# A change to a kernel

A Trainium2 kernel in raw Bass. Each change is traced through the code before it is run; then its result is given, and at the end why.

## The inputs

From the reference program:

~~~python
kernel_name = 'mk_hybrid_d1_jaxref_r8_621e21'
~~~

The reference program's inputs, by name, type and shape:

~~~text
L0_attn_a_q: float32 [4, 1024, 128]
L0_attn_a_w_qs: float32 [128, 1024]
L0_attn_a_w_ks: float32 [128, 1024]
L0_attn_a_w_vs: float32 [128, 1024]
L0_attn_a_w_rel_pos_k: float32 [192, 1024]
L0_attn_a_rel_embed_bias: float32 [1, 8, 1, 128]
L0_attn_a_rel_pos_bias: float32 [1, 8, 1, 128]
L0_attn_a_w_out: float32 [1024, 128]
L0_attn_a_b_out: float32 [128]
L0_attn_b_Wq: float32 [128, 128]
L0_attn_b_bq: float32 [128]
L0_attn_b_Wk: float32 [128, 8]
L0_attn_b_bk: float32 [8]
L0_attn_b_Wv: float32 [128, 8]
L0_attn_b_bv: float32 [8]
L0_attn_b_Wo: float32 [128, 128]
L0_attn_b_bo: float32 [128]
L0_ffn_Wg: float32 [8, 128]
L0_ffn_W1: float32 [8, 512, 128]
L0_ffn_b1: float32 [8, 512]
L0_ffn_Wo: float32 [128, 256]
L0_ffn_bo: float32 [128]
~~~

## The kernel

This version passes the check below. Parts that the changes do not touch are left out, as marked.

~~~python
import math
from contextlib import ExitStack
import numpy as np
import concourse.bass as bass
from concourse import mybir
from concourse.alu_op_type import AluOpType as ALU
F32 = mybir.dt.float32
F32R = mybir.dt.float32r
U32 = mybir.dt.uint32
ACT = mybir.ActivationFunctionType
AX = mybir.AxisListType.X
B, L, D = 4, 1024, 128
NT = B * L // 128
H, DK = 8, 128
NF = 96
E, FH = 8, 256
HB, DB = 16, 8
EPS_LN = 1e-5
# ... lines 19 to 25 stand in the diff
NQ = NTI // 4
NFT, NFL = 75, 64
NDUP = 128 - NFT
NFB = NFT + NFL - NDUP
NHC = B * H
# ... lines 31 to 45 stand in the diff
    return lambda b, bank: [("ln_stats", p, b), ("ln_total", p, b), ("ln_scale", p, b, 0), ("ln_turn", p, b, 0, bank),
                            ("ln_scale", p, b, 1), ("ln_turn", p, b, 1, bank)]
def gates(g, b):
    return [(u, g, b) for u in ("gt_logits", "gt_best", "gt_place", "gt_share", "gt_combine")]
# ... lines 50 to 110 left out
def plan_f(f):
    p = []
    side = splits(2 * f + 1)(B - 1, 7) + gates(f, B - 1) + ([] if f else [("b_prepare",)])
# ... lines 114 to 126 left out
    return p + [("f_merge", f, NT - 1), ("f_fin", f, NT - 1), ("f_proj", f, NT - 1)] + side
def spread(many, few, start=0):
    r, at = list(many[:start]), 0
    rest = many[start:]
    for i, m in enumerate(rest):
        r.append(m)
        upto = len(few) * (i + 1) // len(rest)
        r += few[at:upto]
        at = upto
# ... lines 136 to 150 stand in the diff
        m = prepare(n + 1)[:AHEAD]
        k = AHEAD // 3
# ... lines 153 to 160 stand in the diff
        r, prev = [], []
        price, pw = [], 0
# ... lines 163 to 170 stand in the diff
                    prev.append(("b_norm", b, g, ch))
        return r, prev, price
    out = first(0) + prepare(0) + chain(0)
    late, tail = splits(2)(B - 1, 7) + [("xb_bias", b) for b in range(B)], []
# ... lines 175 to 184 stand in the diff
        side = spread(side, late, 9) if side else late
        late = [("b_norm2", b, g, 1)]
        if g == 3:
            late += [(u, b, half) for half in range(2) for u in ("b_out", "b_out2")]
        if g == 0 and b:
            late += splits(3)(b - 1, 7) + gates(1, b - 1)
        total, goal, done, spent = sum(price), sum(cost(u) for u in side), 0, 0
# ... lines 192 to 203 stand in the diff
    return e.matmul(out, ll, rh, start=False, stop=True)
def over(ap, *pairs):
    return bass.AP(ap.tensor, ap.offset, [ap.ap[0], *[list(q) for q in pairs]])
class Program:
    def __init__(self, nc, dram):
        self.nc, self.dr = nc, dram
        self.ctx = ExitStack()
        with self.ctx as ctx:
            self.S = {n: ctx.enter_context(nc.semaphore(n)) for n in SIGNALS}
            self.d_x = [ctx.enter_context(nc.semaphore(f"d_x{b}")) for b in range(B)]
# ... lines 214 to 227 left out
    def memory(self):
        nc = self.nc
        keep = lambda n, s, d=F32: self.ctx.enter_context(nc.sbuf_tensor(n, s, d))
        self.ps = self.ctx.enter_context(nc.psum_tensor("ps", [128, 8, 512], F32))
        self.x = keep("x", [128, NT, 128])
        self.ident, self.maskq = keep("ident", [128, 128]), keep("maskq", [128, 512])
        self.iota, self.lowmask = keep("iota", [128, E]), keep("lowmask", [128, 2])
        self.xh, self.xl = keep("p_xh", [128, B * L], F32R), keep("p_xl", [128, B * L], F32R)
# ... lines 236 to 245 left out
        with ExitStack() as c:
            sb = lambda n, s, d=F32: c.enter_context(nc.sbuf_tensor("a_" + n, s, d))
# ... lines 248 to 262 left out
            self.bias = sb("bias", [128, 2, H])
# ... lines 264 to 270 left out
        sb = lambda n, s, d=F32: self.ctx.enter_context(nc.sbuf_tensor("r_" + n, s, d))
        self.Wh, self.Wl = sb("Wh", [128, E, 512], F32R), sb("Wl", [128, E, 512], F32R)
        self.oh, self.ol = sb("oh", [128, 2, 128], F32R), sb("ol", [128, 2, 128], F32R)
        self.fbo = sb("bo", [128, 128])
        self.y, self.yk = sb("y", [128, 2, 512]), sb("yk", [128, 2, 512])
        self.sig = self.y[:, :, :].rearrange("p a (c n) -> p (a c) n", c=2)
        self.gt = self.yk[:, :, :].rearrange("p a (c n) -> p (a c) n", c=2)
        self.acc, self.acc2 = sb("acc", [128, 2, FH]), sb("acc2", [128, 2, FH])
        self.ost = self.acc[:, 0, :].rearrange("p (k d) -> p k d", k=2)
        self.th, self.tl = sb("th", [128, 2, FH], F32R), sb("tl", [128, 2, FH], F32R)
        self.bwh, self.bwl = sb("wh", [128, 6, 128], F32R), sb("wl", [128, 6, 128], F32R)
# ... lines 282 to 294 stand in the diff
        with ExitStack() as c:
            self.w1st, self.w1r = (c.enter_context(nc.sbuf_tensor(n, [128, E, 512], F32)) for n in ("wst", "wr"))
        self.Q = sb("Q", [128, 2, 4, L], F32R)
    def sync(self, e):
        S, dr = self.S, self.dr
        xin = dr["q"].rearrange("(n p) d -> p n d", p=128)
        def weight_loads(h):
            hs = slice(128 * h, 128 * h + 128)
# ... lines 303 to 306 left out
        def bottom_row(out, name, sem, cs):
            v = dr[name][:, cs]
            e.dma_start(out[0:127, :], bass.AP(v.tensor, v.offset, [[0, 127], [1, cs.stop - cs.start]])).then_inc(sem, 16)
# ... lines 310 to 312 left out
        e.dma_start(self.bias[:, :, :], dr["bias_a"].rearrange("d (a h) -> d a h", a=2)).then_inc(S["d_bias"], 16)
# ... lines 314 to 319 left out
        e.dma_start(self.lowmask[:, :], dr["low"]).then_inc(S["d_low"], 16)
# ... lines 321 to 375 left out
        for b in range(B):
            e.wait_ge(S["f_out"], NT + 8 * b + 8)
            e.dma_start(xo[:, 8 * b:8 * b + 8, :], self.x[:, 8 * b:8 * b + 8, :]).then_inc(S["d_out"], 16)
        e.wait_ge(S["d_out"], 16 * B)
    def first_attention_done(self, e):
        S = self.S
        e.wait_ge(S["x_add"], NQ)
        e.wait_ge(S["g_done"], B - 1)
        e.wait_ge(S["out_mm"], NQ)
        e.wait_ge(S["g_mm"], B - 1)
        e.wait_ge(S["g_exp"], B - 1)
        for t in range(NTI - 4, NTI):
            e.wait_ge(self.d_rout[t % 4], 16 * (t // 4 + 1))
    def gpsimd(self, e):
        S = self.S
        cond = dict(pattern=[[-1, 128]], channel_multiplier=1, base=0)
        e.memset(self.ident[:, :], 0.0).then_inc(S["const"], 1)
        e.memset(self.maskq[:, :], 0.0).then_inc(S["const"], 1)
        e.wait_ge(S["const"], 2)
        e.affine_select(out=self.ident[:, :], in_=self.ident[:, :], compare_op=ALU.not_equal, fill=1.0,
                        **cond).then_inc(S["const"], 1)
        e.affine_select(out=self.maskq[:, 384:512], in_=self.maskq[:, 384:512], compare_op=ALU.is_ge, fill=NEG,
                        **cond).then_inc(S["const"], 1)
        e.iota(self.iota[:, :], pattern=[[1, E]], base=0, channel_multiplier=0,
               allow_small_or_imprecise_dtypes=True).then_inc(S["const"], 1)
        self.first_attention_done(e)
# ... lines 402 to 408 stand in the diff
                    n, k = u[2], u[3]
                    i, m = E * n + k, NT * f + n
                    s, at = n % 2, (3, 5, 6, 7).index(k)
                    e.wait_ge(S["f_gate"], 256 * f + i + 1)
                    if at:
                        e.wait_ge(S["pool_acc"], 4 * m + at)
                    e.tensor_tensor(self.acc2[:, s, :], self.acc2[:, s, :], self.gt[:, i % 4, :],
                                    ALU.add).then_inc(S["pool_acc"], 1)
            if f:
                break
# ... lines 419 to 431 stand in the diff
        self.tensor_attention_a(e)
        self.tensor_ffn(e, 0)
        self.tensor_attention_b(e)
        self.tensor_ffn(e, 1)
    def tensor_side(self, e, u):
        S, ps, free = self.S, self.ps, self.bank_free
        if u[0] == "ln_turn":
            _, p, b, half, bank = u
            n = 2 * ln_rank(p, b) + half + 1
            if n == 1:
                e.wait_ge(S["const"], 3)
# ... lines 443 to 449 left out
        elif u[0] == "gt_logits":
# ... lines 451 to 456 left out
            for k in range(8):
                cs = slice(L * b + 128 * k, L * b + 128 * k + 128)
# ... lines 459 to 461 left out
    def tensor_attention_a(self, e):
        S, ps, free = self.S, self.ps, self.bank_free
        xh, xl, ident = self.xh, self.xl, self.ident
        for u in self.plans[0]:
# ... lines 466 to 478 left out
            elif u[0] in ("u", "g"):
                qd, bank = u[1], u[-1]
                hc, half = qd // 2, qd % 2
                b, slot = hc // H, hc % 3
# ... lines 483 to 501 left out
            elif u[0] == "r":
                _, t, k = u
                I, qd, s = t % 8, t // 4, t // 4 % 2
# ... lines 505 to 521 left out
            elif u[0] == "s":
# ... lines 523 to 532 left out
                for k in range(2):
                    cs = slice(L * b + 512 * k, L * b + 512 * k + 512)
# ... lines 535 to 546 left out
            elif u[0] == "pv":
                _, qd, j = u
                slot, b = (8 * qd + j) % 3, qd // 16
# ... lines 550 to 559 left out
            elif u[0] == "out":
                _, qd, bank = u
                slot = qd // 2 % 3
                e.wait_ge(S["o_lo"], qd + 1)
                e.wait_ge(*free[bank])
                for k in range(4):
                    cs = slice(128 * k, 128 * k + 128)
# ... lines 567 to 570 left out
        free[6] = S["o_lo"], NQ
    def tensor_ffn(self, e, f):
        S, ps, free = self.S, self.ps, self.bank_free
        if f == 0:
            self.first_attention_done(e)
        for u in self.plans[1 + 2 * f]:
            if u[0] == "f":
                _, _, n, k = u
                i = E * n + k
                b, hb, cs = n // 8, ps[:, i % 4, :], slice(128 * n, 128 * n + 128)
# ... lines 581 to 601 left out
            elif u[0] == "f_proj":
                n = u[2]
                m, s, yb = NT * f + n, n % 2, ps[:, 6, 0:128]
                e.wait_ge(S["f_tlo"], m + 1)
                if m == 0:
                    e.wait_ge(S["wo_lo"], 1)
                e.wait_ge(*free[6])
                for k in range(2):
                    cs = slice(128 * k, 128 * k + 128)
                    e.matmul(yb, self.th[:, s, cs], self.oh[:, k, :], start=k == 0, stop=False)
                    e.matmul(yb, self.th[:, s, cs], self.ol[:, k, :], start=False, stop=False)
                    i = e.matmul(yb, self.tl[:, s, cs], self.oh[:, k, :], start=False, stop=k == 1)
                i.then_inc(S["f_proj"], 1)
                free[6] = S["f_out"], m + 1
            else:
                self.tensor_side(e, u)
    def tensor_attention_b(self, e):
        S, ps, free = self.S, self.ps, self.bank_free
        xh, xl, ident = self.xh, self.xl, self.ident
        nin = nmax = nst = nsh = ndiag = 0
# ... lines 622 to 681 stand in the diff
                off = max(0, 128 * (J - 4 * ch))
                got, masked = group_masks[b, g, ch, J]
                e.wait_ge(S["b_exp"], got)
                if J >= 4 * ch:
                    e.wait_ge(S["b_masked"], masked)
                if g == 0 and J == 4 * ch + 3:
                    e.wait_ge(S["b_vals"], b + 1)
                if J == 4 * ch + 3:
# ... lines 690 to 724 stand in the diff
        self.scalar_attention_a(e)
        self.scalar_ffn(e, 0)
        self.scalar_attention_b(e)
        self.scalar_ffn(e, 1)
    def scalar_side(self, e, u):
        S, ps = self.S, self.ps
# ... lines 731 to 733 left out
        elif u[0] == "ln_turn":
            _, p, b, half, bank = u
            cs = slice(L * b + 512 * half, L * b + 512 * half + 512)
            e.wait_ge(S["ln_t"], 2 * ln_rank(p, b) + half + 1)
            e.activation(self.xh[:, cs], ps[:, bank, :], ACT.Copy).then_inc(S["xn_hi"], 1)
            if p == 0:
                if b >= 2:
                    e.wait_ge(S["pv_mm"], 128 * (b - 1))
                e.activation(self.nath[:, b % 2, 4 * half:4 * half + 4, :], self.xn[:, :, :], ACT.Copy).then_inc(S["nat_hi"], 1)
        elif u[0] == "gt_place":
# ... lines 744 to 746 left out
            e.activation(self.pv2[:, :, :], self.pv2[:, :, :], ACT.Exp).then_inc(S["g_exp"], 1)
    def scalar_weights(self, e, h):
        S = self.S
# ... lines 750 to 753 left out
    def scalar_attention_a(self, e):
        S, ps = self.S, self.ps
        e.wait_ge(S["wg_diff"], 1)
        e.activation(self.wgh[:, :], self.wgs[:, :], ACT.Copy).then_inc(S["wg_hi"], 1)
        for u in self.plans[0]:
# ... lines 759 to 772 left out
            elif u[0] == "u":
                _, qd, side, bank = u
# ... lines 775 to 787 left out
            elif u[0] == "exp":
# ... lines 789 to 793 left out
                e.activation(w, w, ACT.Exp, bias=self.nm[:, t % 8:t % 8 + 1], scale=-1.0,
                             accum_out=self.ls[:, t % 16:t % 16 + 1]).then_inc(S["p_exp"], 1)
            elif u[0] == "t":
# ... lines 797 to 800 left out
                e.activation(self.Ph[:, n % 3, :], ps[:, 4 + n % 2, :], ACT.Copy).then_inc(S["p_hi"], 1)
            elif u[0] == "pv" and u[2] == 7:
# ... lines 803 to 806 left out
                e.activation(self.osh[:, :], ps[:, 6, :], ACT.Copy).then_inc(S["o_hi"], 1)
    def scalar_ffn(self, e, f):
        S, ps = self.S, self.ps
        if f == 0:
            self.first_attention_done(e)
            for k in range(E):
                if k % 2 == 0:
                    e.wait_ge(S["w1_even"], k // 2 + 1)
                else:
                    e.wait_ge(S["w1_odd"], k // 2 + 1)
                e.activation(self.Wh[:, k, :], self.w1st[:, k, :], ACT.Copy).then_inc(S["w1_hi"], 1)
            e.wait_ge(S["d_wo"], 16)
            e.activation(self.oh[:, :, :], self.ost, ACT.Copy).then_inc(S["wo_hi"], 1)
        for u in self.plans[1 + 2 * f]:
            if u[0] == "f":
# ... lines 822 to 838 stand in the diff
            else:
                self.scalar_side(e, u)
    def scalar_attention_b(self, e):
        S, ps = self.S, self.ps
# ... lines 843 to 880 stand in the diff
                if 4 * b + g:
# ... lines 882 to 890 stand in the diff
        self.steps = 0
        self.vector_attention_a(e)
# ... lines 893 to 898 left out
    def vector_side(self, e, u):
        S, ps, x = self.S, self.ps, self.x
        if u[0] == "ln_stats":
# ... lines 902 to 906 left out
            elif p == 2:
                e.wait_ge(S["f_out"], 8 * b + 8)
            else:
                e.wait_ge(S["b_out"], 2 * b + 2)
# ... lines 911 to 939 left out
        elif u[0] == "ln_turn":
            _, p, b, half, bank = u
            cs = slice(L * b + 512 * half, L * b + 512 * half + 512)
# ... lines 943 to 1004 left out
        S = self.S
# ... lines 1006 to 1031 left out
    def vector_attention_a(self, e):
        S, ps, x = self.S, self.ps, self.x
# ... lines 1034 to 1038 left out
        for u in self.plans[0]:
# ... lines 1040 to 1064 left out
            elif u[0] == "u":
                _, qd, side, bank = u
# ... lines 1067 to 1117 left out
    def vector_ffn(self, e, f):
        S, ps, x = self.S, self.ps, self.x
        if f == 0:
            self.first_attention_done(e)
            for k in range(E):
                if k % 2:
                    e.wait_ge(self.d_w1[k], 48)
                    e.tensor_tensor(self.w1st[:, k, :], self.w1st[:, k, :], self.w1r[:, k, :],
                                    ALU.subtract).then_inc(S["w1_odd"], 1)
                e.wait_ge(S["w1_hi"], k + 1)
                e.tensor_tensor(self.Wl[:, k, :], self.w1st[:, k, :], self.Wh[:, k, :].bitcast(F32),
                                ALU.subtract).then_inc(S["w1_lo"], 1)
            e.wait_ge(S["wo_hi"], 1)
            e.tensor_tensor(self.ol[:, :, :], self.ost, self.oh[:, :, :].bitcast(F32), ALU.subtract).then_inc(S["wo_lo"], 1)
        for u in self.plans[1 + 2 * f]:
            if u[0] == "f":
                _, _, n, k = u
                i, m, s = E * n + k, NT * f + n, n % 2
                first = k < 2
                dst = (self.acc, self.acc2)[k][:, s, :] if first else self.gt[:, i % 4, :]
                if k == 0:
                    if n % 8 == 0:
                        e.wait_ge(S["g_done"], 4 * f + n // 8 + 1)
                    if m == 0:
                        e.wait_ge(S["wo_lo"], 1)
                    if m >= 2:
# ... lines 1144 to 1161 stand in the diff
                if k in (2, 4):
                    e.wait_ge(S["f_gate"], 256 * f + i + 1)
                    if k == 4:
                        e.wait_ge(S["f_acc"], 2 * m + 1)
                    e.tensor_tensor(self.acc[:, s, :], self.acc[:, s, :], self.gt[:, i % 4, :],
                                    ALU.add).then_inc(S["f_acc"], 1)
            elif u[0] == "f_merge":
                n = u[2]
                m, s = NT * f + n, n % 2
                e.wait_ge(S["f_acc"], 2 * m + 2)
                e.wait_ge(S["pool_acc"], 4 * m + 4)
                e.tensor_tensor(self.acc[:, s, :], self.acc[:, s, :], self.acc2[:, s, :], ALU.add).then_inc(S["f_merge"], 1)
            elif u[0] == "f_fin":
                n = u[2]
                s = n % 2
                e.wait_ge(S["f_thi"], NT * f + n + 1)
                e.tensor_tensor(self.tl[:, s, :], ps[:, 4 + s, 0:256], self.th[:, s, :].bitcast(F32),
                                ALU.subtract).then_inc(S["f_tlo"], 1)
            elif u[0] == "f_proj":
# ... lines 1181 to 1184 left out
                if n % 8 == 0:
                    if f == 0:
                        e.wait_ge(S["x_add"], 2 * H * (n // 8 + 1))
                    else:
                        e.wait_ge(S["b_out"], 2 * (n // 8) + 2)
                self.step(e.scalar_tensor_tensor(x[:, n, :], self.fbo[:, :], self.csum[:, n:n + 1], x[:, n, :],
                                                 ALU.mult, ALU.add))
                e.wait_ge(S["dve_step"], self.steps)
# ... lines 1193 to 1207 stand in the diff
        S, ps, x = self.S, self.ps, self.x
        nin = nmax = 0
        for u in self.plans[2]:
            if u[0] == "xb_bias":
                b = u[1]
                if b == 0:
                    e.wait_ge(S["d_bvo"], 16)
                xs = x[:, 8 * b:8 * b + 8, :]
# ... lines 1216 to 1248 stand in the diff
                    e.wait_ge(S["b_init"], 4)
                if I == 7 and q == 0 and part == 0 and 4 * b + g >= 2:
                    e.wait_ge(S["b_nm"], 4 * b + g - 1)
                e.wait_ge(S["b_mmm"], nmax)
                if I // 4 == part:
                    e.tensor_tensor_reduce(
                        out=ps[:, k, 0:w], in0=ps[:, k, 0:w], in1=self.maskq[:, 512 - w:512], scale=1.0, scalar=-3e38,
                        op0=ALU.add, op1=ALU.max, accum_out=to).then_inc(S["b_max"], 1)
                else:
                    e.reduce_max(to, ps[:, k, 0:w], axis=AX).then_inc(S["b_max"], 1)
            elif u[0] == "b_shift":
                _, b, g = u
                n = 4 * b + g
                e.wait_ge(S["b_max"], 48 * n + 48)
                self.step(e.tensor_tensor(self.m4[:, :, :], self.mx[:, g % 2, :, :, 0], self.mx[:, g % 2, :, :, 1], ALU.max))
                e.wait_ge(S["dve_step"], self.steps)
                self.step(e.tensor_scalar(self.m4h[:, :, :], self.m4[:, :, :], -1.0, None, ALU.mult))
                if n:
                    e.wait_ge(S["b_nmt"], 2 * n)
                else:
                    e.wait_ge(S["b_init"], 4)
                e.wait_ge(S["dve_step"], self.steps)
                e.tensor_copy(self.NM[:, :, :, 24], self.m4h[:, :, :].bitcast(F32))
# ... lines 1272 to 1305 stand in the diff
def log_gamma(x):
    f = np.float32
    co = [676.520368121885098567009190444019, -1259.13921672240287047156078755283, 771.3234287776530788486528258894,
# ... lines 1309 to 1317 left out
def features():
# ... lines 1319 to 1330 left out
    pr = (np.exp((lu - ln).astype(f)) + f(1e-8)).astype(f)
    return np.concatenate([fe, fc, pr / pr.max(-1, keepdims=True)], -1).astype(f)
def kernel(**inputs):
# ... lines 1334 to 1344 left out
    def rows(w):
# ... lines 1346 to 1349 left out
    wq = rows(g["attn_b_Wq"].reshape(D, HB, DB)).reshape(D, 512)
    wk = rows(np.repeat(g["attn_b_Wk"][:, None, :], 4, 1)).reshape(D, 128)
    w_b = np.concatenate([wq, wk, g["attn_b_Wo"]], 1)
    bq = rows(g["attn_b_bq"].reshape(HB, DB)).reshape(4, 128)
    bk = rows(np.repeat(g["attn_b_bk"][None], 4, 0))
    bk[:, 24:26] = 1.0
# ... lines 1356 to 1363 stand in the diff
        "q": g["attn_a_q"].reshape(B * L, D),
        "wq_t": g["attn_a_w_qs"].T, "wk_t": g["attn_a_w_ks"].T, "wv_t": g["attn_a_w_vs"].T,
# ... lines 1366 to 1370 left out
        "bvo_b": np.concatenate([g["attn_b_bv"], g["attn_b_bo"]]), "low": low,
# ... lines 1372 to 1382 left out
~~~

## The check

Each version is built for the chip and then run in the instruction-level simulator with its race detector on. The run must end, and the outputs must be finite and agree with the reference within bounds. A version can fail by a data race, a semaphore race, a deadlock, NaN or inf, wrong values, a read of memory that it has not written, or a refusal by the build. The simulator fills memory that was never written with NaN and refuses most reads of bytes that still belong to an earlier tile.

## Change 1, to the kernel above

~~~diff
--- before.py
+++ after.py
@@ -19,7 +19,7 @@
 EPS_TOPK = 1e-9
 RW = 1152
 NSP = 9
-NP = 7
+NP = 4
 AHEAD = 15
 NEG = -1e30
 NTI = H * NT
@@ -31,15 +31,15 @@
 LN_RANK = {(0, 0): 0, (0, 1): 1, (1, 0): 2, (0, 2): 3, (1, 1): 4, (0, 3): 5, (1, 2): 6, (1, 3): 7}
 SC = float(DK) ** -0.5
 SIGNALS = (
-    "const pool_acc b_kzero b_masked w1_even "
+    "const pool_acc b_masked w1_even "
     "d_w d_tab d_tmask d_f0 d_low d_wg d_wgr d_bo d_bias d_wo d_bof d_wb d_wvb d_bq d_bvo d_out "
     "ln_t g_mm prod_mm u_mm ga_mm r_mm s_mm t_mm pv_mm out_mm "
     "f_mm f_tr f_proj b_pmm b_vmm b_mmm b_nmt b_smm b_pvmm b_ot0 b_ot1 b_at b_omm "
     "ln_sd g_exp wg_hi ws_hi wc_hi tab_hi u_hi ga_hi xn_hi nat_hi "
-    "r_act p_exp p_hi o_hi f_sig f_thi w1_hi wo_hi b_whi b_vhi b_y b_yh b_keys b_exp b_os b_ahi "
+    "r_act p_exp p_hi o_hi f_sig f_thi w1_hi wo_hi b_whi b_vhi b_yh b_exp b_os b_ahi "
     "dve_step ln_var ln_xn xn_lo nat_lo wg_diff wg_lo w_mixed ws_lo wc_lo tab_lo x_bias "
     "u_lo ga_lo o_lo r_dve s_add p_lo x_add g_lg g_sub g_done "
-    "f_gate f_acc f_merge f_tlo f_out w1_odd w1_lo wo_lo b_wlo b_vlo b_init b_y2 b_vals b_max "
+    "f_gate f_acc f_merge f_tlo f_out b_scaled w1_odd w1_lo wo_lo b_wlo b_vlo b_init b_y2 b_vals b_max "
     "b_nm b_q2 b_ao0 b_ao1 b_alo b_out xb_bias"
 ).split()
 def splits(p):
@@ -136,15 +136,13 @@
     return r
 def plan_b():
     def first(b):
-        keys = [[("b_keys", b, half, q) for q in range(4)] for half in range(2)]
-        return [("b_in", b, 4, 0), ("b_in", b, 4, 1), ("b_in2", b, 4, 0), ("b_in2", b, 4, 1)] + keys[0] + [
-            ("b_in", b, 0, 0), ("b_in", b, 0, 1), ("b_in2", b, 0, 0), ("b_in2", b, 0, 1)] + keys[1] + [("b_vals", b)]
+        return [("b_in", b, g, half) for g in (4, 0) for half in range(2)] + [("b_vals", b)]
     def prepare(n):
         if n > 15:
             return []
         b, g = n // 4, n % 4
-        m = [("b_max", b, g, I, q, part) for I in range(7, -1, -1) for q in range(4) for part in range(1 + I // 4)]
-        q = [(u, b, g + 1, half) for u in ("b_in", "b_in2") for half in range(2)] if g < 3 else first(b + 1) if b + 1 < B else []
+        m = [("b_max", b, g, I, q, part) for I in range(7, -1, -1) for part in range(1 + I // 4) for q in range(4)]
+        q = [("b_in", b, g + 1, half) for half in range(2)] if g < 3 else first(b + 1) if b + 1 < B else []
         return spread(m[:32], q) + m[32:]
     def chain(n):
         b, g = n // 4, n % 4
@@ -153,8 +151,8 @@
         return m[:k] + [("b_shift", b, g)] + m[k:2 * k] + [("b_shift2", b, g, 0)] + m[2 * k:] + [("b_shift2", b, g, 1)]
     def cost(u):
         if u[0] == "b_max":
-            return 65 + min(512, 128 * (u[3] + 1) - 512 * u[5])
-        return {"b_in": 640, "b_in2": 660, "b_keys": 500, "b_vals": 2600, "b_shift": 500, "b_shift2": 800, "ln_stats": 1600,
+            return 100 + min(512, 128 * (u[3] + 1) - 512 * u[5])
+        return {"b_in": 1300, "b_vals": 2600, "b_shift": 500, "b_shift2": 800, "ln_stats": 1600,
                 "ln_total": 900, "ln_scale": 1000, "ln_turn": 600, "gt_logits": 2600, "b_out2": 1300}.get(u[0], 600)
     def finish(n):
         b, g = n // 4, n % 4
@@ -163,8 +161,8 @@
         for ch in range(2):
             for J in range(4 * ch + 3, -1, -1):
                 w = 512 - max(0, 128 * (J - 4 * ch))
-                r += [("b_s", b, g, ch, J, q) for q in range(3)] + prev + [("b_s", b, g, ch, J, 3)]
-                price += [0.75 * w + 54] * 3 + [1.67 * pw] * len(prev[:1]) + [300] * len(prev[1:]) + [0.75 * w + 54]
+                r += [("b_s", b, g, ch, J, 0), ("b_s", b, g, ch, J, 1)] + prev
+                price += [1.6 * w + 80] * 2 + [1.67 * pw] * len(prev[:1]) + [300] * len(prev[1:])
                 pw = w
                 prev = [("b_pv", b, g, ch, J)]
                 if J == 0:
@@ -175,10 +173,10 @@
     for n in range(16):
         b, g = n // 4, n % 4
         main, end, price = finish(n)
-        main = main[:3] + tail + main[3:]
-        price = price[:3] + [500] * len(tail) + price[3:]
+        main = main[:2] + tail + main[2:]
+        price = price[:2] + [500] * len(tail) + price[2:]
         tail = end
-        k = main.index(("b_norm", b, g, 0)) + 6
+        k = main.index(("b_norm", b, g, 0)) + 4
         main.insert(k, ("b_norm2", b, g, 0))
         price.insert(k, 0)
         side = prepare(n + 1)[AHEAD:] + chain(n + 1) if n < 15 else []
@@ -192,12 +190,23 @@
         for i, u in enumerate(main):
             out.append(u)
             done += price[i]
-            while i >= 4 and side and spent * total < goal * done:
-                h = side.pop(0)
-                out.append(h)
-                spent += cost(h)
+            while i >= 2 and side and spent * total < goal * done:
+                for h in side[:2] if [v[0] for v in side[:2]] == ["b_max"] * 2 else side[:1]:
+                    out.append(side.pop(0))
+                    spent += cost(h)
         out += side
-    return out + tail + late
+    out += tail + late
+    ring, at, held, done = (0, 1, 7), 0, {}, []
+    for u in out:
+        shares = u[0] in ("b_in", "b_vals", "b_max", "b_shift2", "b_norm2", "b_out", "b_out2")
+        bank = ring[at % 3] if shares else 7 if u[0] in ("ln_turn", "gt_logits") else None
+        while bank in held or held and u[0] == "b_max" and [v for v in held.values() if v[2] in (u[2], 4)]:
+            done.append(held.pop(next(iter(held))))
+        done.append(u + (bank,) if shares else u)
+        at += shares
+        if u[0] == "b_in":
+            held[bank] = ("b_in2",) + u[1:] + (bank,)
+    return done
 def mm3(e, out, lh, ll, rh, rl):
     e.matmul(out, lh, rh, start=True, stop=False)
     e.matmul(out, lh, rl, start=False, stop=False)
@@ -282,13 +291,14 @@
         self.wvst = sb("wvst", [128, DB])
         self.bvh, self.bvl = sb("vh", [128, DB], F32R), sb("vl", [128, DB], F32R)
         self.bq, self.bvo = sb("bq", [128, 6]), sb("bvo", [128, 136])
+        self.bl = sb("bl", [128, 5])
         self.yh = sb("yh", [128, 2, 512], F32R)
-        self.K, self.V = sb("K", [128, 2, 4, L], F32R), sb("V", [128, 2, 8, 32])
+        self.K, self.V = sb("K", [128, 2, L], F32R), sb("V", [128, 2, 8, 32])
         self.mx = sb("mx", [128, 2, 8, 4, 2])
         self.m4, self.m4h = sb("m4", [128, 8, 4]), sb("m4h", [128, 8, 4], F32R)
         self.NM = sb("NM", [128, 8, 4, 32])
-        self.P = sb("P", [128, NP, 512])
-        self.pst = self.P[:, 0:2, :].rearrange("p a n -> p (a n)")[:, 0:768].rearrange("p (k n) -> p k n", k=6)
+        self.P = sb("P", [128, NP, 2, 512])
+        self.pst = self.P[:, 0, :, :].rearrange("p a n -> p (a n)")[:, 0:768].rearrange("p (k n) -> p k n", k=6)
         self.os_, self.brl = sb("os", [128, 2, 512]), sb("rl", [128, 2, 4, 4])
         self.ao = sb("ao", [128, 2, 8, 128])
         self.ah, self.al = sb("ah", [128, 2, 512], F32R), sb("al", [128, 2, 512], F32R)
@@ -402,7 +412,6 @@
         for k in range(0, E, 2):
             e.wait_ge(self.d_w1[k], 48)
             e.tensor_tensor(self.w1st[:, k, :], self.w1st[:, k, :], self.w1r[:, k, :], ALU.subtract).then_inc(S["w1_even"], 1)
-        e.memset(self.K[:, :, :, :].bitcast(F32), 0.0).then_inc(S["b_kzero"], 1)
         for f in range(2):
             for u in self.plans[1 + 2 * f]:
                 if u[0] == "f" and u[3] in (3, 5, 6, 7):
@@ -419,13 +428,13 @@
             nst = 0
             for u in self.plans[2]:
                 if u[0] == "b_s":
-                    _, b, g, ch, J, q = u
-                    pt, nst = nst % NP, nst + 1
+                    _, b, g, ch, J, pr = u
+                    slot, nst = nst % NP, nst + 1
                     if J >= 4 * ch:
                         off = 128 * (J - 4 * ch)
                         e.wait_ge(S["b_exp"], nst)
-                        e.affine_select(out=self.P[:, pt, off:off + 128], in_=self.P[:, pt, off:off + 128],
-                                        compare_op=ALU.is_ge, fill=0.0, pattern=[[1, 128]], channel_multiplier=-1,
+                        e.affine_select(out=self.P[:, slot, :, off:off + 128], in_=self.P[:, slot, :, off:off + 128],
+                                        compare_op=ALU.is_ge, fill=0.0, pattern=[[0, 2], [1, 128]], channel_multiplier=-1,
                                         base=0).then_inc(S["b_masked"], 1)
     def tensor(self, e):
         self.bank_free = {}
@@ -622,60 +631,61 @@
         group_masks = {}
         for u in self.plans[2]:
             if u[0] == "b_in":
-                _, b, g, half = u
+                _, b, g, half, bank = u
                 cs = slice(L * b + 512 * half, L * b + 512 * half + 512)
                 if nin == 0:
                     e.wait_ge(S["b_wlo"], 1)
                     e.wait_ge(S["b_vlo"], 1)
-                    e.wait_ge(S["b_init"], 4)
+                    e.wait_ge(S["b_init"], 5)
                 if g == 4:
                     e.wait_ge(S["xn_lo"], 2 * ln_rank(2, b) + half + 1)
-                e.wait_ge(*free[7])
+                e.wait_ge(*free[bank])
                 nin += 1
-                mm3(e, ps[:, 7, :], self.bwh[:, g, :], self.bwl[:, g, :], xh[:, cs], xl[:, cs]).then_inc(S["b_pmm"], 1)
-                free[7] = S["b_y"], nin
+                mm3(e, ps[:, bank, :], self.bwh[:, g, :], self.bwl[:, g, :], xh[:, cs], xl[:, cs]).then_inc(S["b_pmm"], 1)
+                free[bank] = S["b_y2"], nin
             elif u[0] == "b_vals":
-                b = u[1]
-                e.wait_ge(*free[7])
+                _, b, bank = u
+                e.wait_ge(*free[bank])
                 for j in range(8):
                     cs = slice(L * b + 128 * j, L * b + 128 * j + 128)
-                    i = mm3(e, ps[:, 7, 8 * j:8 * j + 8], xh[:, cs], xl[:, cs], self.bvh[:, :], self.bvl[:, :])
+                    i = mm3(e, ps[:, bank, 8 * j:8 * j + 8], xh[:, cs], xl[:, cs], self.bvh[:, :], self.bvl[:, :])
                 i.then_inc(S["b_vmm"], 1)
-                free[7] = S["b_vals"], b + 1
+                free[bank] = S["b_vals"], b + 1
             elif u[0] == "b_max":
-                _, b, g, I, q, part = u
-                bank, nmax = nmax % 3, nmax + 1
-                w = min(512, 128 * (I + 1) - 512 * part)
+                _, b, g, I, q, part, bank = u
+                w, nmax = min(512, 128 * (I + 1) - 512 * part), nmax + 1
                 if I == 7 and q == 0 and part == 0:
                     e.wait_ge(S["b_y2"], 10 * b + 4 + 2 * g)
-                    if g == 0:
-                        e.wait_ge(S["b_keys"], 8 * b + 8)
                 e.wait_ge(*free[bank])
-                e.matmul(ps[:, bank, 0:w], self.Q[:, b % 2, g, 128 * I:128 * I + 128],
-                         self.K[:, b % 2, q, 512 * part:512 * part + w], start=True, stop=True).then_inc(S["b_mmm"], 1)
+                rows = slice(32 * q, 32 * q + 32)
+                e.matmul(ps[:, bank, 0:w], self.Q[rows, b % 2, g, 128 * I:128 * I + 128],
+                         self.K[rows, b % 2, 512 * part:512 * part + w], start=True, stop=True).then_inc(S["b_mmm"], 1)
                 free[bank] = S["b_max"], nmax
             elif u[0] == "b_shift2":
-                _, b, g, half = u
+                _, b, g, half, bank = u
                 if half == 0:
                     e.wait_ge(S["b_nm"], 4 * b + g + 1)
-                e.wait_ge(*free[7])
+                e.wait_ge(*free[bank])
                 for k in range(4):
-                    i = e.transpose(ps[:, 7, 128 * k:128 * k + 128],
+                    i = e.transpose(ps[:, bank, 128 * k:128 * k + 128],
                                     self.NM[:, 4 * half + k, :, :].rearrange("p q r -> p (q r)"), ident[:, :])
                 nsh += 1
                 i.then_inc(S["b_nmt"], 1)
-                free[7] = S["b_q2"], nsh
+                free[bank] = S["b_q2"], nsh
             elif u[0] == "b_s":
-                _, b, g, ch, J, q = u
+                _, b, g, ch, J, pr = u
                 off = max(0, 128 * (J - 4 * ch))
-                bank, nst = 3 + nst % 3, nst + 1
-                e.wait_ge(*free[bank])
+                nst += 1
                 e.wait_ge(S["b_q2"], 2 * (4 * b + g) + ch + 1)
-                e.matmul(ps[:, bank, off:512], self.K[:, b % 2, q, 128 * J:128 * J + 128],
-                         self.Q[:, b % 2, g, 512 * ch + off:512 * ch + 512], start=True, stop=True).then_inc(S["b_smm"], 1)
-                free[bank] = S["b_exp"], nst
+                for k in range(2):
+                    bank, rows = 2 + 2 * pr + k, slice(64 * pr + 32 * k, 64 * pr + 32 * k + 32)
+                    e.wait_ge(*free[bank])
+                    i = e.matmul(ps[:, bank, off:512], self.K[rows, b % 2, 128 * J:128 * J + 128],
+                                 self.Q[rows, b % 2, g, 512 * ch + off:512 * ch + 512], start=True, stop=True)
+                    free[bank] = S["b_exp"], nst
+                i.then_inc(S["b_smm"], 1)
                 ndiag += J >= 4 * ch
-                if q == 3:
+                if pr == 1:
                     group_masks[b, g, ch, J] = nst, ndiag
             elif u[0] == "b_pv":
                 _, b, g, ch, J = u
@@ -690,35 +700,35 @@
                     e.wait_ge(*free[6])
                 for q in range(4):
                     i = e.matmul(ps[32 * q:32 * q + 32, 6, off:512], self.V[:, b % 2, J, :],
-                                 self.P[:, (got - 4 + q) % NP, off:512], start=J == 4 * ch + 3, stop=J == 0,
+                                 self.P[:, (got - 2 + q // 2) % NP, q % 2, off:512], start=J == 4 * ch + 3, stop=J == 0,
                                  skip_group_check=True)
                 i.then_inc(S["b_pvmm"], 1)
                 free[6] = S["b_os"], 2 * (4 * b + g) + ch + 1
             elif u[0] == "b_norm2":
-                _, b, g, ch = u
+                _, b, g, ch, bank = u
                 e.wait_ge(S["b_os"], 2 * (4 * b + g) + ch + 1)
-                e.wait_ge(*free[7])
+                e.wait_ge(*free[bank])
                 for t in range(4):
-                    i = e.transpose(ps[:, 7, 128 * t:128 * t + 128], self.os_[:, ch, 128 * t:128 * t + 128], ident[:, :])
+                    i = e.transpose(ps[:, bank, 128 * t:128 * t + 128], self.os_[:, ch, 128 * t:128 * t + 128], ident[:, :])
                 i.then_inc(S[("b_ot0", "b_ot1")[ch]], 1)
-                free[7] = S[("b_ao0", "b_ao1")[ch]], 4 * b + g + 1
+                free[bank] = S[("b_ao0", "b_ao1")[ch]], 4 * b + g + 1
             elif u[0] == "b_out":
-                _, b, half = u
+                _, b, half, bank = u
                 e.wait_ge(S["b_ao0"], 4 * b + 4)
                 e.wait_ge(S["b_ao1"], 4 * b + 4)
-                e.wait_ge(*free[7])
+                e.wait_ge(*free[bank])
                 for k in range(4):
-                    i = e.transpose(ps[:, 7, 128 * k:128 * k + 128], self.ao[:, b % 2, 4 * half + k, :], ident[:, :])
+                    i = e.transpose(ps[:, bank, 128 * k:128 * k + 128], self.ao[:, b % 2, 4 * half + k, :], ident[:, :])
                 i.then_inc(S["b_at"], 1)
-                free[7] = S["b_alo"], 2 * b + half + 1
+                free[bank] = S["b_alo"], 2 * b + half + 1
             elif u[0] == "b_out2":
-                _, b, half = u
-                e.wait_ge(*free[7])
+                _, b, half, bank = u
+                e.wait_ge(*free[bank])
                 for k in range(4):
                     cs = slice(128 * k, 128 * k + 128)
-                    i = mm3(e, ps[:, 7, cs], self.ah[:, half, cs], self.al[:, half, cs], self.bwh[:, 5, :], self.bwl[:, 5, :])
+                    i = mm3(e, ps[:, bank, cs], self.ah[:, half, cs], self.al[:, half, cs], self.bwh[:, 5, :], self.bwl[:, 5, :])
                 i.then_inc(S["b_omm"], 1)
-                free[7] = S["b_out"], 2 * b + half + 1
+                free[bank] = S["b_out"], 2 * b + half + 1
             else:
                 self.tensor_side(e, u)
     def scalar(self, e):
@@ -822,17 +832,15 @@
                 _, _, n, k = u
                 i = E * n + k
                 e.wait_ge(S["f_mm"], 256 * f + i + 1)
-                if i >= 4:
+                if f or i >= 4:
                     e.wait_ge(S["f_gate"], 256 * f + i - 3)
-                elif f:
-                    e.wait_ge(S["b_y2"], 10 * B)
                 e.activation(self.sig[:, i % 4, :], ps[:, i % 4, FH:512], ACT.Sigmoid).then_inc(S["f_sig"], 1)
             elif u[0] == "f_fin":
                 n = u[2]
                 e.wait_ge(S["f_tr"], NT * f + n + 1)
                 e.activation(self.th[:, n % 2, :], ps[:, 4 + n % 2, 0:256], ACT.Copy).then_inc(S["f_thi"], 1)
             elif u[0] == "b_prepare":
-                e.wait_ge(S["d_wb"], 16)
+                e.wait_ge(S["b_scaled"], 1)
                 e.activation(self.bwh[:, :, :], self.pst, ACT.Copy).then_inc(S["b_whi"], 1)
                 e.wait_ge(S["d_wvb"], 16)
                 e.activation(self.bvh[:, :], self.wvst[:, :], ACT.Copy).then_inc(S["b_vhi"], 1)
@@ -843,38 +851,24 @@
         nin = nst = 0
         for u in self.plans[2]:
             if u[0] == "b_in":
-                g, k = u[2], nin % 2
-                e.wait_ge(S["b_pmm"], nin + 1)
-                if nin >= 2:
-                    e.wait_ge(S["b_y2"], nin - 1)
-                else:
-                    e.wait_ge(S["f_gate"], 256)
-                e.activation(self.y[:, k, :], ps[:, 7, :], ACT.Identity, bias=self.bq[:, g:g + 1],
-                             scale=DB ** -0.5 if g < 4 else 1.0).then_inc(S["b_y"], 1)
+                g, bank, k = u[2], u[4], nin % 2
                 nin += 1
-                e.wait_ge(S["b_y"], nin)
-                e.activation(self.yh[:, k, :], self.y[:, k, :], ACT.Copy).then_inc(S["b_yh"], 1)
-            elif u[0] == "b_keys":
-                _, b, half, q = u
-                if b == 0 and half == 0 and q == 0:
-                    e.wait_ge(S["b_kzero"], 1)
-                if q == 0:
-                    e.wait_ge(S["b_y2"], 10 * b + half + 1)
-                    if b >= 2 and half == 0:
-                        e.wait_ge(S["b_smm"], 48 * 4 * (b - 1))
-                os = slice(512 * half, 512 * half + 512)
-                e.activation(self.K[32 * q:32 * q + 32, b % 2, q, os], self.yk[32 * q:32 * q + 32, half, :],
-                             ACT.Copy).then_inc(S["b_keys"], 1)
+                m = 0 if g < 4 else 1
+                e.wait_ge(S["b_pmm"], nin)
+                if nin > 2:
+                    e.wait_ge(S["b_y2"], nin - 2)
+                e.activation(self.yh[:, k, :], ps[:, bank, :], ACT.Identity, bias=self.bl[:, g:g + 1],
+                             scale=self.lowmask[:, m:m + 1]).then_inc(S["b_yh"], 1)
             elif u[0] == "b_s":
-                _, b, g, ch, J, q = u
+                _, b, g, ch, J, pr = u
                 off = max(0, 128 * (J - 4 * ch))
-                pt, bank, nst = nst % NP, 3 + nst % 3, nst + 1
+                slot, bank, nst = nst % NP, 2 + 2 * pr, nst + 1
                 e.wait_ge(S["b_smm"], nst)
                 if nst > NP:
-                    e.wait_ge(S["b_pvmm"], (nst - 1 - NP) // 4 + 1)
+                    e.wait_ge(S["b_pvmm"], (nst - 1 - NP) // 2 + 1)
                 elif nst == 1:
                     e.wait_ge(S["b_wlo"], 1)
-                e.activation(self.P[:, pt, off:512], ps[:, bank, off:512], ACT.Exp).then_inc(S["b_exp"], 1)
+                e.activation(self.P[:, slot, :, off:512], ps[:, bank:bank + 2, off:512], ACT.Exp).then_inc(S["b_exp"], 1)
             elif u[0] == "b_norm":
                 _, b, g, ch = u
                 e.wait_ge(S["b_pvmm"], 12 * (4 * b + g) + (4 if ch == 0 else 12))
@@ -882,9 +876,11 @@
                     e.wait_ge(S[("b_ot0", "b_ot1")[ch]], 4 * b + g)
                 e.activation(self.os_[:, ch, :], ps[:, 6, :], ACT.Copy).then_inc(S["b_os"], 1)
             elif u[0] == "b_out":
-                _, b, half = u
+                _, b, half, bank = u
                 e.wait_ge(S["b_at"], 2 * b + half + 1)
-                e.activation(self.ah[:, half, :], ps[:, 7, :], ACT.Copy).then_inc(S["b_ahi"], 1)
+                if b:
+                    e.wait_ge(S["b_omm"], 2 * b + half - 1)
+                e.activation(self.ah[:, half, :], ps[:, bank, :], ACT.Copy).then_inc(S["b_ahi"], 1)
             else:
                 self.scalar_side(e, u)
     def vector(self, e):
@@ -1144,18 +1140,16 @@
                         e.wait_ge(S["f_tr"], m - 1)
                 elif k == 1 and m >= 2:
                     e.wait_ge(S["f_merge"], m - 1)
-                elif k in (2, 3) and n:
+                elif k in (2, 3) and m:
                     e.wait_ge(S["pool_acc"], 4 * m - (1 if k == 2 else 0))
-                elif k == 4 and n:
+                elif k == 4 and m:
                     e.wait_ge(S["f_acc"], 2 * m)
-                elif k == 5 and n:
+                elif k == 5 and m:
                     e.wait_ge(S["pool_acc"], 4 * m - 2)
                 elif k == 6:
                     e.wait_ge(S["f_acc"], 2 * m + 1)
                 elif k == 7:
                     e.wait_ge(S["pool_acc"], 4 * m + 1)
-                if f and n == 0 and k > 1:
-                    e.wait_ge(S["b_keys"], 8 * B)
                 e.wait_ge(S["f_sig"], 256 * f + i + 1)
                 e.scalar_tensor_tensor(dst, ps[:, i % 4, 0:FH], self.comb[:, n, k:k + 1], self.sig[:, i % 4, :],
                                        ALU.mult, ALU.mult).then_inc(S["f_gate"], 1)
@@ -1193,15 +1187,21 @@
                 e.wait_ge(S["f_proj"], m + 1)
                 e.tensor_tensor(x[:, n, :], ps[:, 6, 0:128], x[:, n, :], ALU.add).then_inc(S["f_out"], 1)
             elif u[0] == "b_prepare":
+                e.wait_ge(S["d_wb"], 16)
+                e.tensor_scalar(self.pst[:, 0:4, :], self.pst[:, 0:4, :], DB ** -0.5, None, ALU.mult).then_inc(S["b_scaled"], 1)
                 e.wait_ge(S["b_whi"], 1)
                 e.tensor_tensor(self.bwl[:, :, :], self.pst, self.bwh[:, :, :].bitcast(F32), ALU.subtract).then_inc(S["b_wlo"], 1)
                 e.wait_ge(S["b_vhi"], 1)
                 e.tensor_tensor(self.bvl[:, :], self.wvst[:, :], self.bvh[:, :].bitcast(F32), ALU.subtract).then_inc(S["b_vlo"], 1)
                 e.wait_ge(S["d_bq"], 16)
+                e.wait_ge(S["d_low"], 16)
                 e.tensor_scalar(self.bq[:, 0:4], self.bq[:, 0:4], DB ** -0.5, None, ALU.mult).then_inc(S["b_init"], 1)
                 e.memset(self.NM[:, :, :, :], 0.0).then_inc(S["b_init"], 1)
                 e.memset(self.V[:, :, :, :], 1.0).then_inc(S["b_init"], 1)
                 e.memset(self.mx[:, :, :, :, :], NEG * 10).then_inc(S["b_init"], 1)
+                e.wait_ge(S["b_init"], 1)
+                e.tensor_scalar(self.bl[:, 0:4], self.bq[:, 0:4], self.lowmask[:, 0:1], None, ALU.mult)
+                e.tensor_scalar(self.bl[:, 4:5], self.bq[:, 4:5], self.lowmask[:, 1:2], None, ALU.mult).then_inc(S["b_init"], 1)
             else:
                 self.vector_side(e, u)
     def vector_attention_b(self, e):
@@ -1216,33 +1216,28 @@
                 e.wait_ge(S["f_out"], 8 * b + 8)
                 e.tensor_tensor(xs, xs, over(self.bvo[:, 8:136], (0, 8), (1, 128)), ALU.add).then_inc(S["xb_bias"], 1)
             elif u[0] == "b_in2":
-                _, b, g, half = u
+                _, b, g, half, bank = u
                 k, nin = nin % 2, nin + 1
-                os, m = slice(512 * half, 512 * half + 512), 0 if g < 4 else 1
-                dst = self.Q[:, b % 2, g, os] if g < 4 else self.yk[:, half, :]
-                if nin == 1:
-                    e.wait_ge(S["d_low"], 16)
-                    e.wait_ge(S["pool_acc"], 4 * NT)
-                if g == 4 and b:
-                    e.wait_ge(S["b_keys"], 8 * b - 4 + 4 * half)
-                if g == 0 and half == 0 and b >= 2:
-                    e.wait_ge(S["b_smm"], 48 * 4 * (b - 1))
+                os = slice(512 * half, 512 * half + 512)
+                dst = self.Q[:, b % 2, g, os] if g < 4 else self.K[:, b % 2, os]
+                if g == 4 and half == 0 and b >= 2:
+                    e.wait_ge(S["b_smm"], 24 * 4 * (b - 1))
                 e.wait_ge(S["b_yh"], nin)
-                e.scalar_tensor_tensor(dst, self.yh[:, k, :].bitcast(F32), self.lowmask[:, m:m + 1], self.y[:, k, :],
-                                       ALU.mult, ALU.add).then_inc(S["b_y2"], 1)
+                e.scalar_tensor_tensor(dst, ps[:, bank, :], self.bq[:, g:g + 1], self.yh[:, k, :].bitcast(F32),
+                                       ALU.add, ALU.subtract).then_inc(S["b_y2"], 1)
             elif u[0] == "b_vals":
-                b = u[1]
+                _, b, bank = u
                 if b >= 2:
                     e.wait_ge(S["b_pvmm"], 48 * (b - 1))
                 if b == 0:
                     e.wait_ge(S["b_init"], 4)
                     e.wait_ge(S["d_bvo"], 16)
                 e.wait_ge(S["b_vmm"], b + 1)
-                e.tensor_tensor(self.V[:, b % 2, :, 0:8], ps[:, 7, 0:64].rearrange("p (j d) -> p j d", d=8),
+                e.tensor_tensor(self.V[:, b % 2, :, 0:8], ps[:, bank, 0:64].rearrange("p (j d) -> p j d", d=8),
                                 over(self.bvo[:, 0:8], (0, 8), (1, 8)), ALU.add).then_inc(S["b_vals"], 1)
             elif u[0] == "b_max":
-                _, b, g, I, q, part = u
-                k, nmax = nmax % 3, nmax + 1
+                _, b, g, I, q, part, k = u
+                nmax += 1
                 w = min(512, 128 * (I + 1) - 512 * part)
                 to = self.mx[:, g % 2, I, q, part:part + 1]
                 if nmax == 1:
@@ -1272,34 +1267,36 @@
                 e.scalar_tensor_tensor(self.NM[:, :, :, 25], self.m4[:, :, :], -1.0, self.m4h[:, :, :].bitcast(F32),
                                        ALU.mult, ALU.subtract).then_inc(S["b_nm"], 1)
             elif u[0] == "b_shift2":
-                _, b, g, half = u
+                _, b, g, half, bank = u
                 os = slice(512 * half, 512 * half + 512)
                 e.wait_ge(S["b_nmt"], 2 * (4 * b + g) + half + 1)
-                e.tensor_tensor(self.Q[:, b % 2, g, os], ps[:, 7, :], self.Q[:, b % 2, g, os].bitcast(F32),
+                e.tensor_tensor(self.Q[:, b % 2, g, os], ps[:, bank, :], self.Q[:, b % 2, g, os].bitcast(F32),
                                 ALU.add).then_inc(S["b_q2"], 1)
             elif u[0] == "b_norm2":
-                _, b, g, ch = u
+                _, b, g, ch, bank = u
                 e.wait_ge(S[("b_ot0", "b_ot1")[ch]], 4 * b + g + 1)
+                if 4 * b + g:
+                    e.wait_ge(S[("b_ao0", "b_ao1")[ch]], 4 * b + g)
                 if g == 0 and ch == 0 and b >= 2:
                     e.wait_ge(S["b_at"], 2 * (b - 1))
-                v = ps[:, 7, :].rearrange("p (t q r) -> p t q r", t=4, q=4)
+                v = ps[:, bank, :].rearrange("p (t q r) -> p t q r", t=4, q=4)
                 self.step(e.reciprocal(self.brl[:, ch, :, :], v[:, :, :, 8]))
                 e.wait_ge(S["dve_step"], self.steps)
                 dst = self.ao[:, b % 2, 4 * ch:4 * ch + 4, 32 * g:32 * g + 32].rearrange("p t (q d) -> p t q d", q=4)
                 e.tensor_tensor(dst, v[:, :, :, 0:8], over(self.brl[:, ch, :, :], (4, 4), (1, 4), (0, 8)),
                                 ALU.mult).then_inc(S[("b_ao0", "b_ao1")[ch]], 1)
             elif u[0] == "b_out":
-                _, b, half = u
+                _, b, half, bank = u
                 e.wait_ge(S["b_ahi"], 2 * b + half + 1)
-                e.tensor_tensor(self.al[:, half, :], ps[:, 7, :], self.ah[:, half, :].bitcast(F32),
+                e.tensor_tensor(self.al[:, half, :], ps[:, bank, :], self.ah[:, half, :].bitcast(F32),
                                 ALU.subtract).then_inc(S["b_alo"], 1)
             elif u[0] == "b_out2":
-                _, b, half = u
+                _, b, half, bank = u
                 n0 = 8 * b + 4 * half
                 if half == 0:
                     e.wait_ge(S["xb_bias"], b + 1)
                 e.wait_ge(S["b_omm"], 2 * b + half + 1)
-                e.tensor_tensor(x[:, n0:n0 + 4, :], ps[:, 7, :].rearrange("p (k d) -> p k d", k=4), x[:, n0:n0 + 4, :],
+                e.tensor_tensor(x[:, n0:n0 + 4, :], ps[:, bank, :].rearrange("p (k d) -> p k d", k=4), x[:, n0:n0 + 4, :],
                                 ALU.add).then_inc(S["b_out"], 1)
             else:
                 self.vector_side(e, u)
@@ -1356,8 +1353,8 @@
     bias_b = np.concatenate([bq, bk.reshape(1, 128), np.zeros((1, 128), np.float32)], 0).T
     low = np.zeros((128, 2), np.float32)
     for q in range(4):
-        low[32 * q + 8:32 * q + 16, 0] = -1.0
-        low[32 * q + 16:32 * q + 24, 1] = -1.0
+        low[32 * q + 8:32 * q + 16, 0] = 1.0
+        low[32 * q + 16:32 * q + 24, 1] = 1.0
     wg, w1 = g["ffn_Wg"].T, g["ffn_W1"].transpose(2, 0, 1).reshape(D, E * 512)
     wg_last, w1_last = (np.concatenate([w[D - 1:D], np.zeros_like(w[0:1])], 0) for w in (wg, w1))
     arrays = {
~~~

### Trace

1. The hunks, in order.
- Constants: `NP` 7 to 4. Semaphores `b_kzero`, `b_y`, `b_keys` go; `b_scaled` arrives.
- `plan_b`: `b_keys` units go, `b_max` loops part before q, `b_s` comes in pairs, insertion offsets change, and a final pass assigns banks from ring (0, 1, 7) and places `b_in2`.
- Memory: `bl` [128,5] is new; `K` is [128,2,L]; `P` is [128,4,2,512]; `pst` lies in P slot 0.
- GpSimd: the K memset goes; `affine_select` covers two heads.
- TensorE: banks come from the tuple; `b_max` and `b_s` contract 32 rows; `b_s` uses banks 2..5.
- ScalarE: `yh` comes straight from PSUM; exp reads two banks; `b_out` gains a `b_omm` wait.
- VectorE: FFN waits change; weights are scaled; `bl` is made; `b_in2` reads PSUM; `b_norm2` gains a wait.
- Host: `low` becomes +1.

2. Space. K falls from 32768 to 8192 bytes per partition, P grows from 14336 to 16384, and `bl` adds 20. The total shrinks. Q is 32768 bytes and w1st plus w1r are 32768, so Q still lies over them; VectorE's last w1st read precedes its Q writes, and the last w1r reads precede `w1_even`/`w1_odd`, on which the `Wh` copies depend. The shift against the `a_` buffers is covered for printed compute by `first_attention_done`; the load waits are left out.

3. Weights and biases. `pst` has 1024 elements available in P slot 0 and takes 768. VectorE waits `d_wb` 16, scales `pst[:, 0:4]`, and increments `b_scaled`. ScalarE waits for it and copies to `bwh`; VectorE waits `b_whi` before re-reading `pst`. The first exp waits `b_wlo`, so P slot 0 is not overwritten early. Slots 0..3 are the four wq groups; wk and Wo remain unscaled.
`b_init` counts bq 1, NM 2, V 3, mx 4, the second `bl` write 5. `wait_ge(S["b_init"], 1)` guards bq before `bl` reads it. Could `bl[:, 0:4]`, which carries no increment, be unfinished at 5? The Trainium skill describes VectorE as strict FIFO, with the next op not starting before the pipe empties unless it is not held. The two ops start in the same quadrant, so is start order enough? Both are tiny in-order ops through one pipe, and the increment comes from the later one's completion. `b_shift` relies on the same shape with its two NM writes, but the FIFO is the support. TensorE's first `b_in` waits 5, and ScalarE follows through `b_pmm`. This leaves only a small doubt.

4. Values of Q and K. On a low row ScalarE writes yh = round(ps*1 + bl); VectorE writes (ps + bq) - yh, the remainder. Elsewhere yh = 0*ps + 0 = 0, so dst is the rounded value. Q's low rows are 8..15 with column 0, K's 16..23 with column 1, matching `m`. K rows 24, 25 have bias 1 and mask 0, so they stay 1. The sign change in `low` matches the subtraction. Operands are one PSUM tensor, a [P,1] scalar and one SBUF tensor: legal. Without zeroed K planes, `rows = slice(32 * q, 32 * q + 32)` restricts the sum to the head; all 128 K rows are written by `b_in2`.

5. Row tiles in PSUM. Q and K share start partitions 0, 32, 64, 96, which the Trainium skill's TensorE page lists as tile positions. PSUM rules warn that different row tiles writing one bank and quadrant together collide. For `b_s`, heads 0..3 use banks 2, 3, 4, 5, one each. For `b_max`, four q take ring banks such as 0, 1, 7, 0; the fourth waits `free[0]` = `b_max` of the first, so that write has been drained and read. This closes.

6. Ring and held units. Start: b_in(0,4,0) takes 0, b_in(0,4,1) takes 1, b_in(0,0,0) takes 7. b_in(0,0,1) wants 0, held, so `b_in2` for the first is emitted, then the unit. `b_vals` wants 1 and pops the second. The first `b_max` has g 0; it pops everything while a 4 or 0 is held. Removal is FIFO, so `b_in2` order equals `b_in` order, as `nin`, `b_yh` and `free[bank] = S["b_y2"], nin` need. Group g needs `b_y2` 10b+4+2g: two for K, then 2(g+1), correct, and all emitted first. A `b_in` for g+1 amid `b_max` of g is popped when its bank comes round, or by `ln_turn`/`gt_logits` on 7. Their own tensor wait lines are left out.
`yh` parity: third use waits `b_y2` 1, the last wait is 38 for nin 40, both two uses back.

7. Exp pipeline. Pair p has indices 2p and 2p+1. Index 4 (nst 5) waits `b_pvmm` (5-1-4)//2+1 = 1, which is the pv of pair 0; it was emitted after pair 1. Index 100 waits 49; the last, 383, waits 190. Each is an earlier plan unit. Bank 2 is rewritten only after `b_exp` of the previous even unit. PV reads slots `(got - 2 + q // 2) % NP` with `q % 2`: the right pair. Masks: `ndiag` and GpSimd both count one per `b_s` with J >= 4ch; pattern [[0,2],[1,128]] keeps column >= partition for both heads.

8. Does the `i >= 2` change put a unit before what it needs? At n=15 `side` is just `b_norm2(3,2,1)`. `main` begins with two `b_s`, then tail's `b_pv`, then `b_norm`. At i=2 `b_norm2` is emitted before `b_norm`. TensorE then waits `b_os` 30. Is this a deadlock? ScalarE runs `b_norm` without having any `b_norm2` unit, and it waits `b_pvmm` 180, from the `b_pv` already issued ahead. `b_os` arrives and the queue moves. The order costs time only. At other n, at least nine side units precede `late`.

9. Buffer reuse in K, Q, V. A group has 12 pairs, so 24 `b_s`; for b=2, K slot 0 waits `24 * 4 * 1` = 96, batch 0 complete; b=3 waits 192. The removed Q wait for g=0 is covered because the g=4 unit comes first on VectorE. The `b_max` reads of K finished before VectorE's own `b_max` units. V's threshold 48(b-1) still equals 12*4 per batch. `b_shift2` rewrites Q only after all 48 maxima of the group.

10. FFN 1 boundary. `sig` and `gt` alias y and yk, which attention b no longer touches. ScalarE at f=1, i=0 waits `f_gate` 253, the gate of i=252 on slot 0. VectorE at m=32: k=2 waits `pool_acc` 127, k=3 128, k=4 `f_acc` 64, k=5 126; these are the previous readers of slots 2, 3, 0, 1. The removed `b_keys`, `b_y2` and kzero waits guarded only the vanished uses.

11. The rest. `b_out` on ScalarE waits `b_omm` 2b+half-1; for b=1, half 0 that is 1, the previous reader of ah[0]. `b_norm2` waits `b_ao` 4b+g, its own previous count, before rewriting `brl`. Each `b_in` or `b_out` bank read by both engines is ordered ScalarE first, by `b_yh` or `b_ahi`, and released after VectorE. One exp over two banks is an SBUF write of a PSUM read the Trainium skill allows on trn2.

12. No fault was found. The riskiest new access is bank sharing among `b_in`, `b_max` and the bank-7 units with the late `b_in2` read; `free[bank] = S["b_y2"], nin` and the `while bank in held` pass close it. Residual doubt lies in the left-out side and load lines. The forecast is a pass.

Verdict before the run: it passes the check (chance of passing: 84 in 100).

### Result

The version failed with a data race.

~~~text
RaceCondition: Single-core race (core 0)
WRITE(r_ah) without proper synchronization with prior op READ(r_ah) which is PE instruction #12646, but this WRITE is only synchronized with PE instructions through #12644.
Prior Instruction I-20509 :  PE Matmult out=[dt.float32@ps_set+512:[[4096, 128], [1, 128]]] in=[dt.float32r@r_wl_set+640:[[768, 128], [1, 128]], dt.float32r@r_ah_set:[[1024, 128], [1, 128]]] start_tensor_calc=False stop_tensor_calc=False tile_size=(128, 128) tile_position=(0, 0) 
Current Instruction I-28364 : ACT Activation wait:S[b_omm]>=5 out=[dt.float32r@r_ah_set:[[1024, 128], [1, 512]]] in=[dt.float32@ps_set:[[4096, 128], [1, 512]], 0, 1, 0] func=ActivationFunctionType.Copy  update:S[b_ahi]++1
~~~

## Trying a fix

ACT's write of `ah[:, 0, :]` waits `b_omm` 5, which is 2*3+0-1: `b_out` of batch 3, half 0. PE #12646 writes bank 1 at column 0 from `ah` offset 0 and `bwl` group 5: the second product of `b_out2`. By position, #12644 is likely the last transpose of `b_out`, reached through `b_at` 7, so the read belongs to `b_out2` of the same half and runs before its operand is written. Both units used bank 7, so `free[7]` made `b_out2` wait for `b_alo`. In this `b_out2` the change's `e.wait_ge(*free[bank])` names the next ring bank, whose release says nothing about `ah` or `al`. `b_out2` must wait for `b_alo` 2b+half+1 itself; that covers both operands, as VectorE waits `b_ahi`. The other printed ring units wait for their operands.

~~~diff
--- before.py
+++ after.py
@@ -724,4 +724,5 @@
             elif u[0] == "b_out2":
                 _, b, half, bank = u
+                e.wait_ge(S["b_alo"], 2 * b + half + 1)
                 e.wait_ge(*free[bank])
                 for k in range(4):
~~~

`b_alo` rises once per `b_out`, in plan order, so 2b+half+1 is the count for this half, and it follows `b_ahi`. The matmuls then read finished `ah` and `al`. No deadlock should come: `b_out` precedes `b_out2` on all three engines, and PE has already issued the transposes. No space changes. The risk is FFN 1, which the first run may not have reached, and the final values; the printed `f_gate`, `pool_acc` and `f_acc` counts hold. Chance of passing: 86 in 100.

The patched version passed the check.

The run confirms that `b_out2` lacked an order on its operands, and the added wait cures it; the patched version was not run on a chip. The wait only restores the order that the shared bank gave, and gives up no part of the change. "The other printed ring units wait for their operands" is too broad: `b_vals` has only `e.wait_ge(*free[bank])`, and earlier `b_in` waits on TensorE cover it; the lines that raise `xn_lo`, one of those waits, are left out.

## Why change 1 failed

A wait on a bank's release orders the reuse of that bank; it orders SBUF data that another unit reads only where the write of that data precedes the release. Before the change, in batch 3, one line did both: `e.wait_ge(*free[7])` in `b_out2` followed directly on the `b_alo` release that `b_out` had left for bank 7. The rule, from the Trainium skill's overview, is that engines synchronise only through semaphores. A chip could multiply stale `ah` and `al`, so it is exposed to harm too (not run).

The trace in hindsight. Step 11 left a gap. It examined `e.wait_ge(S["b_omm"], 2 * b + half - 1)`, the guard for overwriting `ah` after the previous batch's reader, and never asked what makes `b_out2` read `ah` and `al` after they are written. Its statement that banks are "released after VectorE" concerns the bank, not the SBUF operands. Step 12 named bank sharing as the riskiest access, but closed it with the `b_in` release and the `while bank in held` pass, neither of which concerns `b_out2`.

The printed diff showed it. `b_out2` has only `e.wait_ge(*free[bank])`, and `at += shares` advances the ring between `b_out` and `b_out2`. Listing the writer of each operand of the `mm3` call would have found no wait there on `b_ahi` or `b_alo`.

To carry over. When units that shared one PSUM bank are given separate banks, check each wait taken from the old bank's release for the SBUF data it also ordered. For every matmul operand, find a wait, at the matmul or earlier on TensorE, for an increment that comes after the operand's write.
